# A change to a kernel

A Trainium2 kernel in raw Bass. Each change is traced through the code before it is run; then its result is given, and at the end why.

## The inputs

The reference program's inputs, by name, type and shape:

~~~text
x: float32 [4, 256, 128]
fside_16xSxS_0: float32 [16, 256, 256]
cond_64: float32 [4, 64]
mask_BxS_bk0: bool [4, 256]
mask_BxS_bf1: bool [4, 256]
L0_cond_g_in: float32 [128]
L0_cond_null_attn_bias: float32 [16]
L0_cond_Wq: float32 [128, 1024]
L0_cond_Wkv: float32 [128, 128]
L0_cond_Wo: float32 [1024, 128]
L0_cond_g_out: float32 [128]
L1_cond_g_norm: float32 [128]
L1_cond_Wq: float32 [128, 1024]
L1_cond_Wkv: float32 [128, 128]
L1_cond_q_scale: float32 [64]
L1_cond_k_scale: float32 [64]
L1_cond_null_attn_bias: float32 [16]
L1_cond_w0: float32 [1, 128]
L1_cond_b0: float32 [128]
L1_cond_g0: float32 [128]
L1_cond_w1: float32 [128, 128]
L1_cond_b1: float32 [128]
L1_cond_g1: float32 [128]
L1_cond_w2: float32 [128, 16]
L1_cond_b2: float32 [16]
L1_cond_Wout: float32 [1024, 128]
L1_cond_g_out: float32 [128]
L2_cond_wt: float32 [8, 128]
L2_cond_wg: float32 [8, 64]
L2_cond_w_gate: float32 [8, 128, 64]
L2_cond_w_up: float32 [8, 128, 64]
L2_cond_w_down: float32 [8, 64, 128]
L2_cond_sw_gate: float32 [128, 128]
L2_cond_sw_up: float32 [128, 128]
L2_cond_sw_down: float32 [128, 128]
L3_cond_wt: float32 [8, 128]
L3_cond_wg: float32 [8, 64]
L3_cond_w_gate: float32 [8, 128, 64]
L3_cond_w_up: float32 [8, 128, 64]
L3_cond_w_down: float32 [8, 64, 128]
L3_cond_sw_gate: float32 [128, 128]
L3_cond_sw_up: float32 [128, 128]
L3_cond_sw_down: float32 [128, 128]
~~~

## The kernel

This version passes the check below. Parts that the changes do not touch are left out, as marked.

~~~python
from contextlib import ExitStack
import numpy as np
import concourse.bass as bass
from concourse import mybir
F32 = mybir.dt.float32
F32R = mybir.dt.float32r
U8 = mybir.dt.uint8
ALU = mybir.AluOpType
ACT = mybir.ActivationFunctionType
AX = mybir.AxisListType
P = 128
B, N, D = 4, 256, 128
H, DH = 16, 64
INNER = H * DH
TILES = B * N // P
E, M, SM, G = 8, 64, 128, 64
EPS = 1e-5
FAR = 1e30
HALF_T = 512
EXPERT_TILES = E * M // P
DOWN_TILES = EXPERT_TILES + 1
CREDIT = 1
ANSWERS = 2 * B
STEPS = 16
PAIRS = H // 2
QKV = INNER + 2 * DH + H
KV = QKV - INNER
QUADS = [(0, 2 * g, 0) for g in range(4)] + [(1, 2 * g, kb) for g in range(4) for kb in range(2)]
NB_SLOTS, PROB_SLOTS, PT_SLOTS = 8, 8, 3
def layer_of(s):
    return s // B
def attention_order():
    items = []
    def put(at, kind, s, n=0):
        items.append((at, len(items), kind, s, n))
    for s in range(ANSWERS):
        base = STEPS * s
        first = 0.5 if s == 0 else 0.0
# ... lines 39 to 70 left out
        for u, (half, pair, kb) in enumerate(QUADS):
# ... lines 72 to 77 left out
        for half in range(2):
# ... lines 79 to 95 left out
    for n, at in enumerate((10, 17)):
# ... lines 97 to 111 left out
ORDER = attention_order()
QUADS_OF = {(half, pair + j): [u for u, (h, p, _) in enumerate(QUADS) if (h, p) == (half, pair)][-1]
            for half, pair, _ in QUADS for j in range(2)}
class Ring:
    def __init__(self, name, kinds, sem, banks):
        self.banks = banks
        self.full = sem(name + "_full")
        self.free = [sem(f"{name}_free{i}") for i in range(2)]
        self.at = {item: c for c, item in enumerate(it for it in ORDER if it[0] in kinds)}
    def bank(self, *item):
        return self.banks[self.at[item] % 2]
    def needs(self, *item):
        c = self.at[item]
        return self.free[c % 2], c // 2
    def filled(self, *item):
        return self.full, self.at[item] + 1
    def frees(self, *item):
        return self.free[self.at[item] % 2]
    def emptied(self, *item):
        c = self.at[item]
        return self.free[c % 2], c // 2 + 1
class Waits:
    def __init__(self, eng):
        self.eng, self.seen = eng, {}
    def wait_ge(self, which, value):
        if value > self.seen.get(which.name, 0):
            self.seen[which.name] = value
            self.eng.wait_ge(which, value)
class Chain:
    def __init__(self, eng, sem):
        self.eng, self.sem, self.base, self.n = eng, sem, 0, 0
    def __call__(self, instruction):
        instruction.then_inc(self.sem, 1)
        self.n += 1
        return instruction
    def settle(self):
        self.eng.wait_ge(self.sem, self.base + self.n)
    def enter(self, iteration, per_iteration):
        self.before, self.per = self.base + self.n, per_iteration
        self.base, self.n = self.before + iteration * per_iteration, 0
    def leave(self, iterations):
        assert self.n == self.per, (self.n, self.per)
        self.base, self.n = self.before + iterations * self.per, 0
def build(nc, a, out):
    with ExitStack() as ctx:
        _build(nc, ctx, a, out)
def _build(nc, ctx, a, out):
    def sb(name, shape, dt=F32):
        return ctx.enter_context(nc.sbuf_tensor("sb_" + name, shape, dt))
    def sem(name):
        return ctx.enter_context(nc.semaphore(name))
    bank = [ctx.enter_context(nc.psum_tensor(f"bank{i}", [P, 512], F32)) for i in range(8)]
    s_ring = Ring("s", ("S",), sem, bank[0:2])
    t_ring = Ring("t", ("xt", "kt", "qt", "T", "Z", "h", "ht", "table"), sem, bank[2:4])
    o_bank = bank[4:6]
    p_ring = Ring("p", ("kv", "q", "W", "NW"), sem, bank[6:8])
    ident = sb("ident", [P, P])
    x_sb = sb("x", [P, TILES, D])
    with ExitStack() as first:
        bias0 = first.enter_context(nc.sbuf_tensor("sb_bias0", [P, H, P], F32))
        bias1 = first.enter_context(nc.sbuf_tensor("sb_bias1", [P, H, N], F32))
    moe = Moe(sb, sem, bank, ident, x_sb)
    sb("rest_of_bias", [P, H * (P + N) - Moe.WEIGHT_WORDS])
    attention = ctx.enter_context(ExitStack())
    permanent = sb
    def sb(name, shape, dt=F32):
        return attention.enter_context(nc.sbuf_tensor("sb_" + name, shape, dt))
    with ExitStack() as early:
        stage = early.enter_context(nc.sbuf_tensor("sb_stage", [P, INNER + 2 * DH], F32))
        mask_u8 = early.enter_context(nc.sbuf_tensor("sb_mask_u8", [P, 2, B, N], U8))
# ... lines 182 to 206 left out
    out_r = sb("out_r", [P, 2])
    mlp_mv = sb("mlp_mv", [P, 2, 2])
    mlp_var = sb("mlp_var", [P, 2])
    mlp_r = sb("mlp_r", [P, 2])
    xn = sb("xn", [P, 2, D])
    xnT_hi = sb("xnT_hi", [P, N], F32R)
    xnT_lo = sb("xnT_lo", [P, N], F32R)
    kv = sb("kv", [P, 2, KV])
    sq_k = sb("sq_k", [P, 2, DH])
    ss_k = sb("ss_k", [P, 2])
    rk = sb("rk", [P, 2])
    kn = sb("kn", [P, 2, DH])
    k_src = sb("k_src", [P, 2, 2, 3 * DH], F32R)
    k_bd = sb("k_bd", [P, 2, 2, 2, N], F32R)
    v_a = sb("v_a", [P, 2, 2, 2, DH])
    sq = sb("sq", [P, INNER])
    ss = sb("ss", [P, 2, H])
    rq = sb("rq", [P, 2, H])
    qn = sb("qn", [P, 2, INNER])
    qT_hi = sb("qT_hi", [P, 2, PAIRS, N], F32R)
    qT_lo = sb("qT_lo", [P, 2, PAIRS, N], F32R)
    t0 = sb("t0", [P, 2, 2, H])
    low = sb("low", [P, 2, 2, H])
    total = sb("total", [P, 2, 2, H])
    below = sb("below", [P, 2, H])
    p_null = sb("p_null", [P, 2, H])
# ... lines 233 to 249 left out
    table = sq[0:H, 0:N + P]
    scratch = nc.dram_tensor("bias_table", [H, P, N + P], F32, kind="Internal").ap()
    recip_rows = nc.dram_tensor("recip_rows", [ANSWERS, 2, H, P], F32, kind="Internal").ap()
# ... lines 253 to 255 left out
    consts = sem("consts")
# ... lines 257 to 264 left out
    kv_high, kv_low = sem("kv_high"), sem("kv_low")
    q_squared, q_summed, rq_made, qn_made, q_high = (
        sem("q_squared"), sem("q_summed"), sem("rq_made"), sem("qn_made"), sem("q_high"))
    nb_made, masked, probs = sem("nb_made"), sem("masked"), sem("probs")
    v_done, o_even, o_odd = sem("v_done"), sem("o_even"), sem("o_odd")
# ... lines 270 to 279 left out
    def prob_of(s, i):
        half = i // PAIRS
        return prob[:, (STEPS * s + i) % PROB_SLOTS, :, 0:P * (half + 1)]
    def q_emptied(s, half, pair):
        return t_ring.emptied("qt", s, 2 * half + pair // 4) if layer_of(s) else p_ring.emptied("q", s, pair // 2)
    @block.sync
# ... lines 286 to 323 left out
    def _(eng):
        act = eng
        w = Waits(eng)
        act.dma_start(gain_in[:, 0:1], a["L0_cond_g_in"].rearrange("(d o) -> d o", o=1)).then_inc(loaded["wqkv0"], 16)
        act.dma_start(ident[:], a["ident"]).then_inc(loaded["ident"], 16)
        act.dma_start(null_key[:], a["null_key_rows"][0].partition_broadcast(P)).then_inc(loaded["null"], 16)
        act.dma_start(null_bias[:, 0], a["L0_cond_null_attn_bias"].partition_broadcast(P)).then_inc(loaded["null"], 16)
# ... lines 331 to 349 left out
        w.wait_ge(w_scaled, 1)
        act.activation(w_hi[0][:, 0:INNER + 2 * DH], stage[:], ACT.Copy).then_inc(w_high, 1)
        for kind, s, n in ORDER:
            lay, buf = layer_of(s), s % 2
            if kind == "xl":
                w.wait_ge(*t_ring.filled("xt", s, 0))
                act.activation(xnT_hi[:], t_ring.bank("xt", s, 0)[:, 0:N], ACT.Copy).then_inc(xn_high, 1)
            if kind == "kv":
                w.wait_ge(*p_ring.filled("kv", s, 0))
                act.activation(kv[:].rearrange("p t d -> p (t d)"), p_ring.bank("kv", s, 0)[:, 0:2 * KV], ACT.Copy)\
                    .then_inc(p_ring.frees("kv", s, 0), 1)
                if lay == 1:
                    w.wait_ge(*p_ring.emptied("kv", s, 0))
                    act.activation(sq_k[:], kv[:, :, 0:DH], ACT.Square).then_inc(k_squared, 1)
            if kind == "k_hi":
                w.wait_ge(*p_ring.emptied("kv", s, 0))
                act.activation(v_a[:, buf], kv[:, :, DH:2 * DH].unsqueeze(2).to_broadcast([P, 2, 2, DH]), ACT.Copy)\
                    .then_inc(kv_high, 1)
                w.wait_ge(kn_made, s + 1)
                act.activation(k_src[:, :, 0, DH:2 * DH], kn[:], ACT.Copy).then_inc(kv_high, 1)
            if kind == "ke":
                w.wait_ge(*t_ring.filled("kt", s, n))
                act.activation(k_bd[:, buf, :, :, n * P:n * P + P],
                               t_ring.bank("kt", s, n)[:].rearrange("p (a b k) -> p a b k", a=2, b=2), ACT.Copy)\
                    .then_inc(t_ring.frees("kt", s, n), 1)
            if kind == "q_square":
                w.wait_ge(*p_ring.filled("q", s, n))
                w.wait_ge(table_stored, 16)
                if n == 2:
                    w.wait_ge(q_summed, 2 * (s - B) + 1)
                act.activation(sq[:, n % 2 * 512:n % 2 * 512 + 512], p_ring.bank("q", s, n)[:], ACT.Square)\
                    .then_inc(q_squared, 1)
            if kind == "q_hi" and lay == 0:
                w.wait_ge(*p_ring.filled("q", s, n))
                act.activation(qT_hi[:, buf, 2 * n:2 * n + 2].rearrange("p j q -> p (j q)"),
                               p_ring.bank("q", s, n)[:], ACT.Copy).then_inc(q_high, 1)
            if kind == "q_hi" and lay == 1:
                w.wait_ge(*t_ring.filled("qt", s, n))
                t, c = divmod(n, 2)
                act.activation(qT_hi[:, buf, 4 * c:4 * c + 4, t * P:t * P + P],
                               t_ring.bank("qt", s, n)[:].rearrange("p (j q) -> p j q", j=4), ACT.Copy)\
                    .then_inc(q_high, 1)
            if kind == "exp":
                half, pair = divmod(n, PAIRS)
                p = prob_of(s, n)
                for j in range(2):
                    h = 2 * pair + j
                    w.wait_ge(masked, 2 * (STEPS * s + n) + j + 1)
                    act.activation(p[:, j], p[:, j], ACT.Exp, scale=-1.0, bias=low[:, buf, half, h:h + 1],
                                   accum_out=total[:, buf, half, h:h + 1]).then_inc(probs, 1)
            if kind == "T_hi":
                c = len(QUADS) * s + n
                w.wait_ge(*t_ring.filled("T", s, n))
                if c >= PT_SLOTS:
                    w.wait_ge(v_done, c - PT_SLOTS + 1)
                act.activation(pT[:, c % PT_SLOTS].rearrange("p j q -> p (j q)"), t_ring.bank("T", s, n)[:],
                               ACT.Copy).then_inc(t_ring.frees("T", s, n), 1)
            if kind == "O":
                half, g = divmod(n, 4)
                c = 8 * s + n
                u = g if half == 0 else 4 + 2 * g + 1
                w.wait_ge(v_done, len(QUADS) * s + u + 1)
                if s > 0:
                    w.wait_ge(*p_ring.filled("W", s - 1, half))
                src = o_bank[c % 2][0:DH].rearrange("p (j c q) -> p j c q", j=2, c=2)[:, :, 0]
                act.activation(oT[0:DH, half, 2 * g:2 * g + 2], src, ACT.Copy).then_inc(o_even, 1)
            if kind == "null_exp":
                w.wait_ge(below_made, 2 * s + n + 1)
                act.activation(p_null[:, n], below[:, n], ACT.Exp).then_inc(p_null_made, 1)
            if kind == "Ze":
                w.wait_ge(*t_ring.filled("Z", s, n))
                act.activation(zT[:, n], t_ring.bank("Z", s, n)[0:2 * H, 0:P], ACT.Copy)\
                    .then_inc(t_ring.frees("Z", s, n), 1)
            if kind == "We":
                w.wait_ge(*p_ring.filled("W", s, n))
                if s > 0:
                    w.wait_ge(answered, 2 * s - 1 + n)
                act.activation(ln_sb[:, n], p_ring.bank("W", s, n)[:, 0:D], ACT.Copy)\
                    .then_inc(p_ring.frees("W", s, n), 1)
            if kind == "NW":
                w.wait_ge(*p_ring.filled("NW", s, 0))
                act.activation(null_w[:, s], p_ring.bank("NW", s, 0)[0:H, 0:D], ACT.Copy)\
                    .then_inc(p_ring.frees("NW", s, 0), 1)
            if kind == "table_out":
                w.wait_ge(*t_ring.emptied("table", 0, 0))
                act.dma_start(scratch, table.unsqueeze(1).to_broadcast([H, P, N + P])).then_inc(table_stored, 16)
            if kind == "h_norm":
                w.wait_ge(mlp_dve, MLP_DVE_H[n])
# ... lines 438 to 440 left out
    def _(eng):
        pool = eng
        w = Waits(eng)
        w.wait_ge(consts, 1)
        for kind, s, n in ORDER:
            lay, b = layer_of(s), s % B
# ... lines 447 to 468 left out
            if kind == "cut":
# ... lines 470 to 477 left out
                if c >= NB_SLOTS:
                    w.wait_ge(masked, 2 * (c - NB_SLOTS) + 2)
                tile = ((bias0, bias1)[half] if lay == 0 else toep)[:, 2 * pair:2 * pair + 2]
                tile = tile[:, :, N - keys:N] if lay == 1 else tile
# ... lines 482 to 484 left out
            if kind == "scale":
                w.wait_ge(o_even, 8 * s + 4 * n + 4)
                w.wait_ge(o_odd, 8 * s + 4 * n + 4)
                w.wait_ge(recip_loaded, 32 * (2 * s + n) + 32)
                pool.tensor_tensor(oT[:, n], oT[:, n], r_rows[:], ALU.mult).then_inc(scaled, 1)
            if kind == "null":
                w.wait_ge(masked, 2 * (STEPS * s + PAIRS * n + PAIRS))
                pool.tensor_tensor(below[:, n], low[:, s % 2, n], t0[:, s % 2, n], ALU.subtract).then_inc(below_made, 1)
            if kind == "null_sum":
                w.wait_ge(p_null_made, 2 * s + n + 1)
# ... lines 495 to 505 left out
            if kind == "out":
# ... lines 507 to 509 left out
                pool.tensor_scalar(ln_sb[:, n], ln_sb[:, n], out_mv[:, n, 0:1], out_r[:, n:n + 1],
                                   ALU.subtract, ALU.mult).then_inc(pool_step, 1)
                w.wait_ge(pool_step, 2 * c + 1)
                pool.tensor_tensor(ln_sb[:, n], ln_sb[:, n], gain_out[:, lay], ALU.mult).then_inc(pool_step, 1)
# ... lines 514 to 519 left out
            if kind == "w1" and n == 2:
# ... lines 521 to 523 left out
                pool.tensor_tensor(stage[:, 0:INNER].rearrange("p (h d) -> p h d", d=DH),
                                   stage[:, 0:INNER].rearrange("p (h d) -> p h d", d=DH),
                                   null_k[:, 1].unsqueeze(1).to_broadcast([P, H, DH]), ALU.mult)\
                    .then_inc(null_product, 1)
            if kind == "w1" and n == 0:
                w.wait_ge(null_sum, 1)
                pool.tensor_tensor(null_s[:, 1:2], null_s[:, 0:1], minus_half[:, 0:1], ALU.pow).then_inc(null_rs, 1)
        moe.gpsimd(pool)
    @block.vector
    def _(eng):
        dve = eng
        w = Waits(eng)
        chain = Chain(dve, dve_step)
        def weight_null(layer):
            w.wait_ge(null_product, layer + 1)
            product = (prob[:, 0:2].rearrange("p a b (h d) -> p (a b h) d", d=DH) if layer == 0 else
                       stage[:, 0:INNER].rearrange("p (h d) -> p h d", d=DH))
            chain(dve.tensor_reduce(w_null[:], product, AX.X, ALU.add))
            chain.settle()
            chain(dve.tensor_copy(w_hi[layer][:, QKV - H:], w_null[:]))
            chain.settle()
            dve.tensor_tensor(w_lo[layer][:, QKV - H:], w_null[:], w_hi[layer][:, QKV - H:].bitcast(F32), ALU.subtract)\
                .then_inc(w_made, 1)
        dve.memset(minus_half[:], -0.5).then_inc(consts, 1)
        dve.memset(k_src[:].bitcast(F32), 0.0).then_inc(consts, 1)
        w.wait_ge(loaded["null"], 16 * 3)
        dve.tensor_scalar(null_k[:, 0], null_key[:], -0.125, None, ALU.mult).then_inc(null_k_made, 1)
        for kind, s, n in ORDER:
            lay, b, buf = layer_of(s), s % B, s % 2
            if kind == "stats":
                w.wait_ge(loaded["x"], 16)
                if lay == 1:
                    w.wait_ge(answered, 2 * (s - B) + 2)
                for t in range(2):
                    chain(dve.bn_stats(stats[:, t], x_sb[:, 2 * b + t]))
                chain.settle()
                for t in range(2):
# ... lines 561 to 566 left out
            if kind == "norm":
                w.wait_ge(rstd_made, s + 1)
                for t in range(2):
                    dve.tensor_scalar(xn[:, t], x_sb[:, 2 * b + t], mv[:, t, 0:1], rstd[:, t:t + 1],
                                      ALU.subtract, ALU.mult).then_inc(xn_made, 1)
            if kind == "xl":
                w.wait_ge(xn_high, s + 1)
                dve.tensor_tensor(xnT_lo[:], t_ring.bank("xt", s, 0)[:, 0:N], xnT_hi[:].bitcast(F32), ALU.subtract)\
                    .then_inc(t_ring.frees("xt", s, 0), 1)
                if s == 0:
                    w.wait_ge(w_high, 1)
                    dve.tensor_tensor(w_lo[0][:, 0:INNER + 2 * DH], stage[:],
                                      w_hi[0][:, 0:INNER + 2 * DH].bitcast(F32), ALU.subtract).then_inc(w_low, 1)
                    weight_null(0)
                    w.wait_ge(loaded["masks"], 32)
# ... lines 582 to 584 left out
            if kind == "k_norm":
                w.wait_ge(*p_ring.emptied("kv", s, 0))
                if lay == 0:
                    dve.tensor_scalar(kn[:], kv[:, :, 0:DH], -0.125, None, ALU.mult).then_inc(kn_made, 1)
                    dve.tensor_tensor(t0[:, buf], kv[:, :, 2 * DH:],
                                      null_bias[:, 0].unsqueeze(1).to_broadcast([P, 2, H]), ALU.subtract)\
                        .then_inc(dve_step, 1)
                    chain.n += 1
                else:
                    w.wait_ge(k_squared, s - B + 1)
                    chain(dve.tensor_reduce(ss_k[:], sq_k[:], AX.X, ALU.add))
                    chain.settle()
                    dve.tensor_scalar(ss_k[:], ss_k[:], 1e-24, None, ALU.max).then_inc(k_summed, 1)
            if kind == "k_hi" and lay == 1:
                w.wait_ge(rk_made, s - B + 1)
                for t in range(2):
                    ins = dve.scalar_tensor_tensor(kn[:, t], kv[:, t, 0:DH], rk[:, t:t + 1], k_gain[:],
                                                   ALU.mult, ALU.mult)
                ins.then_inc(kn_made, 1)
            if kind == "k_lo":
                w.wait_ge(kv_high, 2 * s + 2)
                dve.tensor_tensor(k_src[:, :, 1, DH:2 * DH], kn[:], k_src[:, :, 0, DH:2 * DH].bitcast(F32),
                                  ALU.subtract).then_inc(kv_low, 1)
            if kind == "q_lo" and lay == 0:
                w.wait_ge(q_high, 4 * s + n + 1)
                dve.tensor_tensor(qT_lo[:, buf, 2 * n:2 * n + 2].rearrange("p j q -> p (j q)"),
                                  p_ring.bank("q", s, n)[:],
                                  qT_hi[:, buf, 2 * n:2 * n + 2].rearrange("p j q -> p (j q)").bitcast(F32),
                                  ALU.subtract).then_inc(p_ring.frees("q", s, n), 1)
            if kind == "q_lo" and lay == 1:
                w.wait_ge(q_high, 4 * s + n + 1)
                t, c = divmod(n, 2)
                dve.tensor_tensor(qT_lo[:, buf, 4 * c:4 * c + 4, t * P:t * P + P],
                                  t_ring.bank("qt", s, n)[:].rearrange("p (j q) -> p j q", j=4),
                                  qT_hi[:, buf, 4 * c:4 * c + 4, t * P:t * P + P].bitcast(F32),
                                  ALU.subtract).then_inc(t_ring.frees("qt", s, n), 1)
            if kind == "q_sums":
                w.wait_ge(q_squared, 4 * (s - B) + 2 * n + 2)
# ... lines 623 to 625 left out
            if kind == "q_norm":
                w.wait_ge(rq_made, 2 * (s - B) + n + 1)
                for c in range(2):
                    r = rq[:, n, 8 * c:8 * c + 8].unsqueeze(2).to_broadcast([P, 8, DH])
                    dve.tensor_tensor(qn[:, n, c * 512:c * 512 + 512].rearrange("p (h d) -> p h d", d=DH),
                                      p_ring.bank("q", s, 2 * n + c)[:].rearrange("p (h d) -> p h d", d=DH), r,
                                      ALU.mult).then_inc(p_ring.frees("q", s, 2 * n + c), 1)
                chain(dve.tensor_tensor(t0[:, buf, n], kv[:, n, 2 * DH:], rq[:, n], ALU.mult))
                chain.settle()
                chain(dve.tensor_tensor(t0[:, buf, n], t0[:, buf, n], null_bias[:, 1], ALU.subtract))
            if kind == "min":
                half, pair = divmod(n, PAIRS)
                c = STEPS * s + n
                keys = P * (half + 1)
                p = prob_of(s, n)
                if pair == 0:
                    chain.settle()
                if c >= PROB_SLOTS:
                    of, i = divmod(c - PROB_SLOTS, STEPS)
                    w.wait_ge(*t_ring.filled("T", of, QUADS_OF[divmod(i, PAIRS)]))
                w.wait_ge(nb_made, c + 1)
                w.wait_ge(*s_ring.filled("S", s, n))
                for j in range(2):
                    h = 2 * pair + j
                    ins = dve.tensor_tensor_reduce(p[:, j], s_ring.bank("S", s, n)[:, j * keys:j * keys + keys],
                                                   nb[:, c % NB_SLOTS, j, 0:keys], 1.0, t0[:, buf, half, h:h + 1],
                                                   ALU.add, ALU.min, low[:, buf, half, h:h + 1])
                    ins.then_inc(masked, 1)
            if kind == "O":
                half, g = divmod(n, 4)
                c = 8 * s + n
                u = g if half == 0 else 4 + 2 * g + 1
                w.wait_ge(v_done, len(QUADS) * s + u + 1)
                if s > 0:
                    w.wait_ge(*p_ring.filled("W", s - 1, half))
                src = o_bank[c % 2][DH:P].rearrange("p (j c q) -> p j c q", j=2, c=2)[:, :, 1]
                dve.tensor_copy(oT[DH:P, half, 2 * g:2 * g + 2], src).then_inc(o_odd, 1)
            if kind == "null_recip":
                w.wait_ge(total_made, 2 * s + n + 1)
                dve.reciprocal(shares[:, n, 1], total[:, buf, n]).then_inc(recip_made, 1)
            if kind == "W_stats":
                w.wait_ge(*p_ring.emptied("W", s, n))
                dve.bn_stats(out_st[:], ln_sb[:, n]).then_inc(out_stats_made, 1)
            if kind == "W_aggr":
                w.wait_ge(out_stats_made, 2 * s + n + 1)
                dve.bn_aggr(out_mv[:, n], out_st[:]).then_inc(out_mv_made, 1)
            if kind == "h":
                w.wait_ge(loaded["mlp"], 16 * 9)
                w.wait_ge(*t_ring.filled("h", 0, n))
                flat_h = mh.rearrange("p n d -> p (n d)")
                src = t_ring.bank("h", 0, n)[:, 0:2 * D]
                if n == 0:
                    dve.tensor_copy(flat_h, src).then_inc(t_ring.frees("h", 0, n), 1)
                else:
                    dve.tensor_tensor(mh, src.rearrange("p (n d) -> p n d", d=D),
                                      mlp_rows[:, 2].unsqueeze(1).to_broadcast([P, 2, D]), ALU.add)\
                        .then_inc(t_ring.frees("h", 0, n), 1)
                w.wait_ge(*t_ring.emptied("h", 0, n))
# ... lines 684 to 689 left out
            if kind == "h_norm":
                w.wait_ge(mlp_pool, n + 1)
                for c in range(2):
                    chain(dve.tensor_scalar(mh[:, c], mh[:, c], mlp_mv[:, c, 0:1], mlp_r[:, c:c + 1],
                                            ALU.subtract, ALU.mult))
                chain.settle()
                dve.tensor_tensor(mh, mh, mlp_rows[:, n].unsqueeze(1).to_broadcast([P, 2, D]), ALU.mult)\
                    .then_inc(mlp_dve, 1)
            if kind == "h_silu":
                w.wait_ge(mlp_act, n + 1)
                chain(dve.tensor_scalar(me, me, 1.0, None, ALU.add))
                chain.settle()
                chain(dve.reciprocal(me, me))
                chain.settle()
                dve.tensor_tensor(mh, mh, me, ALU.mult).then_inc(mlp_dve, 1)
            if kind == "ht":
                w.wait_ge(*t_ring.filled("ht", 0, n))
                dve.tensor_copy(mhT, t_ring.bank("ht", 0, n)[:, 0:N]).then_inc(t_ring.frees("ht", 0, n), 1)
            if kind == "table":
                dve.memset(table[:, N:], -FAR).then_inc(consts, 1)
                w.wait_ge(*t_ring.filled("table", 0, 0))
                w.wait_ge(consts, 3)
                dve.tensor_scalar(table[:, 0:N], t_ring.bank("table", 0, 0)[0:H, 0:N], b2, None, ALU.add)\
                    .then_inc(t_ring.frees("table", 0, 0), 1)
            if kind == "w1":
                body = slice(0, INNER + 2 * DH)
                if n == 0:
                    w.wait_ge(loaded["gains"], 16 * 5)
                    w.wait_ge(loaded["wqkv1"], 32)
                    chain(dve.tensor_scalar(stage[:], stage[:], gain_in[:, 1:2], None, ALU.mult))
                    chain(dve.tensor_tensor(k_gain[:], qk_scale[:, 0], qk_scale[:, 1], ALU.mult))
                    chain(dve.tensor_tensor(null_k[:, 1], null_key[:], null_key[:], ALU.mult))
                    chain.settle()
                    chain(dve.tensor_scalar(k_gain[:], k_gain[:], -8.0, None, ALU.mult))
# ... lines 724 to 739 left out
    def _(eng):
        pe = eng
        w = Waits(eng)
        w.wait_ge(loaded["ident"], 16)
        for kind, s, n in ORDER:
            lay, buf = layer_of(s), s % 2
# ... lines 746 to 753 left out
            if kind == "xt":
                w.wait_ge(xn_made, 2 * s + 2)
                for t in range(2):
                    ins = pe.transpose(dst[:, t * P:t * P + P], xn[:, t], ident[:])
                ins.then_inc(full, 1)
            if kind == "kv":
                w.wait_ge(*t_ring.emptied("xt", s, 0))
                w.wait_ge(w_made, lay + 1)
                w.wait_ge(w_low, lay + 1)
                for t in range(2):
                    for i, (lhs, rhs) in enumerate(((xnT_hi, w_hi), (xnT_hi, w_lo), (xnT_lo, w_hi))):
                        ins = pe.matmul(dst[:, t * KV:t * KV + KV], lhs[:, t * P:t * P + P], rhs[lay][:, INNER:],
                                        start=(i == 0), stop=(i == 2))
                ins.then_inc(full, 1)
            if kind == "q" and lay == 0:
                w.wait_ge(*t_ring.emptied("xt", s, 0))
                w.wait_ge(w_low, 1)
                for j in range(2):
                    cols = slice((2 * n + j) * P, (2 * n + j) * P + P)
                    for i, (lhs, rhs) in enumerate(((w_hi, xnT_hi), (w_hi, xnT_lo), (w_lo, xnT_hi))):
                        ins = pe.matmul(dst[:, j * N:j * N + N], lhs[0][:, cols], rhs[:], start=(i == 0), stop=(i == 2))
                ins.then_inc(full, 1)
            if kind == "q" and lay == 1:
                t, c = divmod(n, 2)
                for i, (lhs, rhs) in enumerate(((xnT_hi, w_hi), (xnT_hi, w_lo), (xnT_lo, w_hi))):
                    ins = pe.matmul(dst[:], lhs[:, t * P:t * P + P], rhs[1][:, c * 512:c * 512 + 512],
                                    start=(i == 0), stop=(i == 2))
                ins.then_inc(full, 1)
            if kind == "qt":
                t, c = divmod(n, 2)
                w.wait_ge(*p_ring.emptied("q", s, n))
                for j in range(4):
                    ins = pe.transpose(dst[:, j * P:j * P + P], qn[:, t, (4 * c + j) * P:(4 * c + j) * P + P], ident[:])
                ins.then_inc(full, 1)
            if kind == "kt":
                w.wait_ge(kv_low, s + 1)
                for part in range(2):
                    for blk, first in enumerate((DH, 0)):
                        at = (2 * part + blk) * P
                        ins = pe.transpose(dst[:, at:at + P], k_src[:, n, part, first:first + P].bitcast(F32), ident[:])
                ins.then_inc(full, 1)
            if kind == "S":
                half, pair = divmod(n, PAIRS)
                c = STEPS * s + n
                if c >= 2:
                    w.wait_ge(masked, 2 * c - 2)
                w.wait_ge(*t_ring.emptied("kt", s, half))
                w.wait_ge(*q_emptied(s, half, pair))
                keys = P * (half + 1)
                dst = s_ring.bank("S", s, n)[:, 0:2 * keys]
                for i, (lhs, part) in enumerate(((qT_hi, 0), (qT_hi, 1), (qT_lo, 0))):
                    ins = pe.matmul(dst, lhs[:, buf, pair, half * P:half * P + P], k_bd[:, buf, part, :, 0:keys],
                                    start=(i == 0), stop=(i == 2))
                ins.then_inc(s_ring.full, 1)
            if kind == "T":
                half, pair, kb = QUADS[n]
                w.wait_ge(probs, 2 * (STEPS * s + PAIRS * half + pair + 2))
                for j in range(4):
                    p = prob_of(s, PAIRS * half + pair + j // 2)
                    ins = pe.transpose(dst[:, j * P:j * P + P], p[:, j % 2, kb * P:kb * P + P], ident[:])
                ins.then_inc(full, 1)
            if kind == "V":
                half, pair, kb = QUADS[n]
                c = len(QUADS) * s + n
                quad = 8 * s + 4 * half + pair // 2
                w.wait_ge(*t_ring.emptied("T", s, n))
                w.wait_ge(kv_high, 2 * s + 2)
                if kb == 0 and quad >= 2:
                    w.wait_ge(o_even, quad - 1)
                    w.wait_ge(o_odd, quad - 1)
                ins = pe.matmul(o_bank[quad % 2][:], v_a[:, buf, kb].rearrange("p c d -> p (c d)"),
                                pT[:, c % PT_SLOTS].rearrange("p j q -> p (j q)"), start=(kb == 0), stop=(kb == half))
                ins.then_inc(v_done, 1)
            if kind == "Z":
                w.wait_ge(shares_made, 2 * s + n + 1)
                pe.transpose(dst[0:2 * H, 0:P], shares[:, n].rearrange("p c h -> p (c h)"), ident[:]).then_inc(full, 1)
            if kind == "W":
                w.wait_ge(loaded["wo"], 16 * 3)
                w.wait_ge(scaled, 2 * s + n + 1)
                w.wait_ge(*p_ring.emptied("NW", lay, 0))
                for j in range(PAIRS):
                    pe.matmul(dst[:, 0:D], oT[:, n, j], wo[lay][:, j], start=(j == 0), stop=False)
                pe.matmul(dst[:, 0:D], zT[0:H, n], null_w[:, lay], start=False, stop=True).then_inc(full, 1)
            if kind == "NW":
                w.wait_ge(loaded["wo"], 16 * 3)
                for j in range(PAIRS):
                    ins = pe.matmul(dst[0:H, 0:D], null_cols[:, j], wo[s][:, j], start=(j == 0), stop=(j == PAIRS - 1))
                ins.then_inc(full, 1)
            if kind == "h":
                w.wait_ge(loaded["mlp"], 16 * 9)
                for c in range(2):
                    lhs, rhs = (pos_rows[:, c * P:c * P + P], w0b0) if n == 0 else (mhT[:, c * P:c * P + P], w1)
                    if n == 1:
                        w.wait_ge(*t_ring.emptied("ht", 0, 0))
                    ins = pe.matmul(dst[:, c * D:c * D + D], lhs, rhs, start=True, stop=True)
                ins.then_inc(full, 1)
            if kind == "ht":
                w.wait_ge(mlp_dve, MLP_DVE_SILU[n])
                for c in range(2):
                    ins = pe.transpose(dst[:, c * P:c * P + P], mh[:, c], ident[:])
                ins.then_inc(full, 1)
            if kind == "table":
                w.wait_ge(*t_ring.emptied("ht", 0, 1))
                pe.matmul(dst[0:H, 0:N], w2, mhT, start=True, stop=True).then_inc(full, 1)
        w.wait_ge(answered, 2 * ANSWERS)
        moe.tensor(pe)
MLP_DVE_VAR, MLP_DVE_H, MLP_DVE_SILU = (1, 4), (2, 5), (3, 6)
class Moe:
    WEIGHT_WORDS = 2 * (2 * DOWN_TILES * P + DOWN_TILES * D + 2 * E) + B + B * P + EXPERT_TILES * P + E * E
    def __init__(self, sb, sem, bank, ident, x_sb):
        self.bank, self.ident, self.x_sb = bank, ident, x_sb
        self.w_raw = [sb(f"moe_w{i}", [P, 2, DOWN_TILES, P]) for i in range(2)]
# ... lines 866 to 874 left out
        self.consts = sem("moe_consts")
# ... lines 876 to 899 left out
    def load(self, sp, a):
        def dma(dst, src):
            sp.dma_start(dst, src).then_inc(self.loaded, 16)
        for i, name in ((0, "L2_cond_"), (1, "L3_cond_")):
            for n, which in enumerate(("gate", "up")):
# ... lines 905 to 917 left out
    N_LOADS = 12 + 4 + 3
    def scalar(self, act):
        bank = self.bank
        for layer in range(2):
            if layer == 0:
                for c in range(2):
                    act.wait_ge(self.x_turned, c + 1)
                    act.activation(self.xT_hi[:, c * 512:c * 512 + 512], bank[c][:], ACT.Copy).then_inc(self.x_hi, 1)
            else:
                act.wait_ge(self.added, 2 + CREDIT)
                act.activation(self.xT_hi[:], self.xT[:], ACT.Copy).then_inc(self.x_hi, 2)
            if layer == 0:
                act.wait_ge(self.loaded, 16 * self.N_LOADS)
                act.activation(self.w_hi[0][:], self.w_raw[0][:], ACT.Copy).then_inc(self.w_hi_done, 1)
            act.wait_ge(self.shifted, layer + 1)
            act.activation(self.score[:], self.score[:], ACT.Exp, scale=0.5).then_inc(self.exps, 1)
            if layer == 0:
                act.activation(self.w_hi[1][:], self.w_raw[1][:], ACT.Copy).then_inc(self.w_hi_done, 1)
            with act.Fori(2 * layer, 2 * layer + 2) as v:
                for m in range(DOWN_TILES):
# ... lines 938 to 940 left out
        for c in range(2):
            act.wait_ge(self.out_turned, c + 1)
            act.activation(self.leak[:, c], bank[c][:], ACT.Copy).then_inc(self.out_ready, 1)
    def prepare(self, dve, chain):
        dve.wait_ge(self.loaded, 16 * self.N_LOADS)
        dve.tensor_copy(self.g_rep[:], self.gT[:].unsqueeze(2).to_broadcast([G, B, P])).then_inc(self.consts, 1)
        dve.tensor_copy(self.sel[:], self.sel_raw[:]).then_inc(self.consts, 1)
    def vector(self, dve, chain):
        bank, score, red = self.bank, self.score, self.red
        def over(x):
            return x.unsqueeze(2).to_broadcast([P, TILES, E])
        def weights_low(layer):
            dve.wait_ge(self.w_hi_done, layer + 1)
            dve.tensor_tensor(self.w_lo[layer][:], self.w_raw[layer][:], self.w_hi[layer][:].bitcast(F32),
                              ALU.subtract).then_inc(self.w_ready, 1)
        for layer in range(2):
            if layer == 0:
# ... lines 958 to 972 left out
            chain.settle()
            dve.tensor_tensor(score[:], lg, over(red[:]), ALU.subtract).then_inc(self.shifted, 1)
            dve.wait_ge(self.exps, layer + 1)
            chain(dve.tensor_reduce(red[:], score[:], AX.X, ALU.add))
# ... lines 977 to 1034 left out
    def gpsimd(self, pool):
        pass
    def tensor(self, pe):
        bank, ident = self.bank, self.ident
        for layer in range(2):
            if layer == 0:
# ... lines 1041 to 1044 left out
                pe.wait_ge(self.x_copied, 2)
                pe.wait_ge(self.consts, 2)
            else:
                pe.wait_ge(self.added, 2 + CREDIT)
# ... lines 1049 to 1062 left out
            with pe.Fori(2 * layer, 2 * layer + 2) as v:
                cols = bass.ds((v - 2 * layer) * HALF_T, HALF_T)
                def down(m):
                    pe.wait_ge(self.hidden, v * DOWN_TILES + m + 1 + CREDIT)
                    if m == 0:
                        pe.wait_ge(self.added, v + CREDIT)
                    return pe.matmul(bank[0][:], self.w_down[layer][:, m], self.hid[:, m], start=(m == 0),
                                     stop=(m == DOWN_TILES - 1))
                for m in range(DOWN_TILES):
                    pe.wait_ge(self.hidden, v * DOWN_TILES + max(m - 1, 0) + CREDIT)
                    for n, (base, ready) in enumerate(((4, self.gate), (6, self.up))):
# ... lines 1074 to 1076 left out
                        pe.matmul(dst, w_hi, self.xT_lo[:, cols], start=False, stop=False)
                        pe.matmul(dst, w_lo, self.xT_hi[:, cols], start=False, stop=True).then_inc(ready, 1)
                    if m < EXPERT_TILES:
                        pe.matmul(bank[2 + m % 2][:], self.sel[:, m], self.wT[:, cols], start=True, stop=True)\
# ... lines 1081 to 1089 left out
    def store(self, sp, out, stored):
        for c in range(2):
            sp.wait_ge(self.out_ready, c + 1)
            sp.dma_start(out.rearrange("(c t p) d -> c p t d", p=P, t=4)[c],
                         self.leak[:, c].rearrange("p (t d) -> p t d", d=D)).then_inc(stored, 16)
        sp.wait_ge(stored, 32)
# ... lines 1096 to 1112 left out
def kernel(**inputs):
# ... lines 1114 to 1143 left out
    aps = {n: nc.dram_tensor("in_" + n, v.shape, mybir.dt.from_np(v.dtype), kind="ExternalInput").ap()
           for n, v in arrays.items()}
    out = nc.dram_tensor("out", (B * N, D), F32, kind="ExternalOutput").ap()
# ... lines 1147 to 1150 left out
~~~

## The check

Each version is built for the chip and then run in the instruction-level simulator with its race detector on. The run must end, and the outputs must be finite and agree with the reference within bounds. A version can fail by a data race, a semaphore race, a deadlock, NaN or inf, wrong values, a read of memory that it has not written, or a refusal by the build. The simulator fills memory that was never written with NaN and refuses most reads of bytes that still belong to an earlier tile.

## Change 1, to the kernel above

~~~diff
--- before.py
+++ after.py
@@ -161,9 +161,9 @@
     def sem(name):
         return ctx.enter_context(nc.semaphore(name))
     bank = [ctx.enter_context(nc.psum_tensor(f"bank{i}", [P, 512], F32)) for i in range(8)]
-    s_ring = Ring("s", ("S",), sem, bank[0:2])
-    t_ring = Ring("t", ("xt", "kt", "qt", "T", "Z", "h", "ht", "table"), sem, bank[2:4])
-    o_bank = bank[4:6]
+    s_banks, s_done = bank[0:3], sem("s_done")
+    t_ring = Ring("t", ("xt", "kt", "qt", "T", "Z", "h", "ht", "table"), sem, bank[3:5])
+    o_bank = bank[5]
     p_ring = Ring("p", ("kv", "q", "W", "NW"), sem, bank[6:8])
     ident = sb("ident", [P, P])
     x_sb = sb("x", [P, TILES, D])
@@ -216,8 +216,8 @@
     ss_k = sb("ss_k", [P, 2])
     rk = sb("rk", [P, 2])
     kn = sb("kn", [P, 2, DH])
-    k_src = sb("k_src", [P, 2, 2, 3 * DH], F32R)
-    k_bd = sb("k_bd", [P, 2, 2, 2, N], F32R)
+    k_src = sb("k_src", [P, 2, 2, 2, DH], F32R)
+    kT = sb("kT", [P, 2, 2, N], F32R)
     v_a = sb("v_a", [P, 2, 2, 2, DH])
     sq = sb("sq", [P, INNER])
     ss = sb("ss", [P, 2, H])
@@ -366,11 +366,12 @@
                 act.activation(v_a[:, buf], kv[:, :, DH:2 * DH].unsqueeze(2).to_broadcast([P, 2, 2, DH]), ACT.Copy)\
                     .then_inc(kv_high, 1)
                 w.wait_ge(kn_made, s + 1)
-                act.activation(k_src[:, :, 0, DH:2 * DH], kn[:], ACT.Copy).then_inc(kv_high, 1)
+                act.activation(k_src[:, :, 0], kn[:].unsqueeze(2).to_broadcast([P, 2, 2, DH]), ACT.Copy)\
+                    .then_inc(kv_high, 1)
             if kind == "ke":
                 w.wait_ge(*t_ring.filled("kt", s, n))
-                act.activation(k_bd[:, buf, :, :, n * P:n * P + P],
-                               t_ring.bank("kt", s, n)[:].rearrange("p (a b k) -> p a b k", a=2, b=2), ACT.Copy)\
+                act.activation(kT[:, buf, :, n * P:n * P + P],
+                               t_ring.bank("kt", s, n)[:, 0:2 * P].rearrange("p (a k) -> p a k", a=2), ACT.Copy)\
                     .then_inc(t_ring.frees("kt", s, n), 1)
             if kind == "q_square":
                 w.wait_ge(*p_ring.filled("q", s, n))
@@ -411,7 +412,7 @@
                 w.wait_ge(v_done, len(QUADS) * s + u + 1)
                 if s > 0:
                     w.wait_ge(*p_ring.filled("W", s - 1, half))
-                src = o_bank[c % 2][0:DH].rearrange("p (j c q) -> p j c q", j=2, c=2)[:, :, 0]
+                src = o_bank[0:DH].rearrange("p (j c q) -> p j c q", j=2, c=2)[:, :, 0]
                 act.activation(oT[0:DH, half, 2 * g:2 * g + 2], src, ACT.Copy).then_inc(o_even, 1)
             if kind == "null_exp":
                 w.wait_ge(below_made, 2 * s + n + 1)
@@ -545,7 +546,6 @@
             dve.tensor_tensor(w_lo[layer][:, QKV - H:], w_null[:], w_hi[layer][:, QKV - H:].bitcast(F32), ALU.subtract)\
                 .then_inc(w_made, 1)
         dve.memset(minus_half[:], -0.5).then_inc(consts, 1)
-        dve.memset(k_src[:].bitcast(F32), 0.0).then_inc(consts, 1)
         w.wait_ge(loaded["null"], 16 * 3)
         dve.tensor_scalar(null_k[:, 0], null_key[:], -0.125, None, ALU.mult).then_inc(null_k_made, 1)
         for kind, s, n in ORDER:
@@ -603,8 +603,8 @@
                 ins.then_inc(kn_made, 1)
             if kind == "k_lo":
                 w.wait_ge(kv_high, 2 * s + 2)
-                dve.tensor_tensor(k_src[:, :, 1, DH:2 * DH], kn[:], k_src[:, :, 0, DH:2 * DH].bitcast(F32),
-                                  ALU.subtract).then_inc(kv_low, 1)
+                dve.tensor_tensor(k_src[:, :, 1], kn[:].unsqueeze(2).to_broadcast([P, 2, 2, DH]),
+                                  k_src[:, :, 0].bitcast(F32), ALU.subtract).then_inc(kv_low, 1)
             if kind == "q_lo" and lay == 0:
                 w.wait_ge(q_high, 4 * s + n + 1)
                 dve.tensor_tensor(qT_lo[:, buf, 2 * n:2 * n + 2].rearrange("p j q -> p (j q)"),
@@ -644,10 +644,10 @@
                     of, i = divmod(c - PROB_SLOTS, STEPS)
                     w.wait_ge(*t_ring.filled("T", of, QUADS_OF[divmod(i, PAIRS)]))
                 w.wait_ge(nb_made, c + 1)
-                w.wait_ge(*s_ring.filled("S", s, n))
+                w.wait_ge(s_done, c + 1)
                 for j in range(2):
                     h = 2 * pair + j
-                    ins = dve.tensor_tensor_reduce(p[:, j], s_ring.bank("S", s, n)[:, j * keys:j * keys + keys],
+                    ins = dve.tensor_tensor_reduce(p[:, j], s_banks[(2 * c + j) % 3][:, 0:keys],
                                                    nb[:, c % NB_SLOTS, j, 0:keys], 1.0, t0[:, buf, half, h:h + 1],
                                                    ALU.add, ALU.min, low[:, buf, half, h:h + 1])
                     ins.then_inc(masked, 1)
@@ -658,7 +658,7 @@
                 w.wait_ge(v_done, len(QUADS) * s + u + 1)
                 if s > 0:
                     w.wait_ge(*p_ring.filled("W", s - 1, half))
-                src = o_bank[c % 2][DH:P].rearrange("p (j c q) -> p j c q", j=2, c=2)[:, :, 1]
+                src = o_bank[DH:P].rearrange("p (j c q) -> p j c q", j=2, c=2)[:, :, 1]
                 dve.tensor_copy(oT[DH:P, half, 2 * g:2 * g + 2], src).then_inc(o_odd, 1)
             if kind == "null_recip":
                 w.wait_ge(total_made, 2 * s + n + 1)
@@ -788,23 +788,23 @@
             if kind == "kt":
                 w.wait_ge(kv_low, s + 1)
                 for part in range(2):
-                    for blk, first in enumerate((DH, 0)):
-                        at = (2 * part + blk) * P
-                        ins = pe.transpose(dst[:, at:at + P], k_src[:, n, part, first:first + P].bitcast(F32), ident[:])
+                    ins = pe.transpose(dst[:, part * P:part * P + P],
+                                       k_src[:, n, part].rearrange("p c d -> p (c d)").bitcast(F32), ident[:])
                 ins.then_inc(full, 1)
             if kind == "S":
                 half, pair = divmod(n, PAIRS)
                 c = STEPS * s + n
                 if c >= 2:
-                    w.wait_ge(masked, 2 * c - 2)
+                    w.wait_ge(masked, 2 * c - 1)
                 w.wait_ge(*t_ring.emptied("kt", s, half))
                 w.wait_ge(*q_emptied(s, half, pair))
                 keys = P * (half + 1)
-                dst = s_ring.bank("S", s, n)[:, 0:2 * keys]
                 for i, (lhs, part) in enumerate(((qT_hi, 0), (qT_hi, 1), (qT_lo, 0))):
-                    ins = pe.matmul(dst, lhs[:, buf, pair, half * P:half * P + P], k_bd[:, buf, part, :, 0:keys],
-                                    start=(i == 0), stop=(i == 2))
-                ins.then_inc(s_ring.full, 1)
+                    for j in range(2):
+                        rows = slice(j * DH, j * DH + DH)
+                        ins = pe.matmul(s_banks[(2 * c + j) % 3][:, 0:keys], lhs[rows, buf, pair, half * P:half * P + P],
+                                        kT[rows, buf, part, 0:keys], start=(i == 0), stop=(i == 2))
+                ins.then_inc(s_done, 1)
             if kind == "T":
                 half, pair, kb = QUADS[n]
                 w.wait_ge(probs, 2 * (STEPS * s + PAIRS * half + pair + 2))
@@ -818,10 +818,10 @@
                 quad = 8 * s + 4 * half + pair // 2
                 w.wait_ge(*t_ring.emptied("T", s, n))
                 w.wait_ge(kv_high, 2 * s + 2)
-                if kb == 0 and quad >= 2:
-                    w.wait_ge(o_even, quad - 1)
-                    w.wait_ge(o_odd, quad - 1)
-                ins = pe.matmul(o_bank[quad % 2][:], v_a[:, buf, kb].rearrange("p c d -> p (c d)"),
+                if kb == 0 and quad >= 1:
+                    w.wait_ge(o_even, quad)
+                    w.wait_ge(o_odd, quad)
+                ins = pe.matmul(o_bank[:], v_a[:, buf, kb].rearrange("p c d -> p (c d)"),
                                 pT[:, c % PT_SLOTS].rearrange("p j q -> p (j q)"), start=(kb == 0), stop=(kb == half))
                 ins.then_inc(v_done, 1)
             if kind == "Z":
~~~

### Trace

1. Hunks in order.
- PSUM split: `s_banks` = banks 0-2 with semaphore `s_done`; `t_ring` moves to banks 3-4; `o_bank` is bank 5 alone; `p_ring` stays on 6-7.
- `k_src` becomes [P,2,2,2,DH]; `k_bd` is replaced by `kT` [P,2,2,N].
- ScalarE `k_hi` and `ke` write the new shapes.
- ScalarE `O` reads the single bank.
- The `k_src` memset is removed, with its `consts` increment.
- VectorE `k_lo` writes both copies.
- VectorE `min` waits on `s_done` and reads `s_banks[(2 * c + j) % 3]`; VectorE `O` reads bank 5.
- TensorE `kt` does one transpose per part.
- TensorE `S` uses row halves, three banks and `masked >= 2 * c - 1`.
- TensorE `V` waits for `o_even` and `o_odd` at `quad`.

2. Keys: is every byte of `k_src` written before it is read, now that the memset is gone? `k_hi` writes `k_src[:, :, 0]`, shape [P,2,2,DH], from `kn[:].unsqueeze(2)` broadcast to the same shape. `k_lo` writes part 1 after `kv_high >= 2s+2`. `kt` waits `kv_low >= s+1`, which follows both. Each transpose takes [P, 128], so PSUM rows 0-63 and 64-127 both hold the key's 64 dimensions. Columns 0-255 of the t bank are written and `ke` reads 0:2*P. No byte is left out.

3. Is `kT` good for `S`? For s=0, n=0: half 0, keys 128. j=0 multiplies rows 0-63 of `qT_hi` by rows 0-63 of `kT`; j=1 does the same with rows 64-127. The operands share a start partition, 0 or 64. The sum is hi·hi + hi·lo + lo·hi per head, which is what the block-diagonal zeros gave before. For half 1, `keys` is 256 fp32 columns, 1 KiB of a 2 KiB bank. The numbers are right.

4. Row tiles: j=0 and j=1 matmuls can run together in different row groups. The Trainium skill's PSUM page says two row tiles must not write one bank at once. Within one c, the banks are `(2c)%3` and `(2c+1)%3`, always different. Each bank sees one open accumulation group, so `start` does not clear another's bits. The increment sits on the last matmul, and the tensor engine page states that matmuls complete in program order, so `s_done` covers j=0 too.

5. Reuse of the three banks. Element e = 2c+j uses bank e%3, so it overwrites element e-3. For c, the elements are 2c and 2c+1, which overwrite 2c-3 and 2c-2. Element 2c-2 is read when `masked` reaches 2c-1.
- c=2: banks 1, 2; displaced elements 1 and 2; wait `masked >= 3`. Correct.
- c=16: elements 32, 33 displace 29, 30; wait 31. Correct.
- Last c=127: elements 254, 255 displace 251, 252; wait 253. Correct.
- c=1: elements 2, 3 use banks 2 and 0; element 3 displaces element 0, so `masked >= 1` is needed. The guard reads `if c >= 2:`, so no wait is issued at c=1.

6. Does another line order c=1 after the read of bank 0? Before `S` at c=1, PE waits on `t_ring.emptied("kt", 0, 0)` and on `q_emptied(0, 0, 1)`, which is `p_ring.emptied("q", 0, 0)`. Both are already met for c=0 with the same values, so `Waits` drops them. VectorE `min` at c=0 waits only for `nb_made >= 1` and `s_done >= 1`; then it reads bank 0 for j=0, keys 0:128. PE's j=1 matmuls at c=1 write bank 0, columns 0:128, over the same partitions. The first `T` waits for `probs >= 4`, hence needs c=1 itself and cannot stand between. The order list is left out, so some other PE item between the two `S` items is not excluded, but the printed PE waits for `probs`, `shares_made` and `scaled` need c=1 first. This leaves bank 0 written by PE and read by VectorE with nothing ordering them. The PSUM page calls such a pairing a collision.

7. The removed memset carried `.then_inc(consts, 1)`. Remaining printed increments: `minus_half` (1) and `memset(table[:, N:], -FAR)` (2). VectorE's `table` item keeps `w.wait_ge(consts, 3)`. Pool's wait for 1 is met by `minus_half`. With only printed increments the count stops at 2 and VectorE waits for ever at `table`. A further increment in unseen lines is possible, but the three original ones match the constant exactly.

8. Which is met earlier on VectorE? `table` follows the position MLP, whose items are placed by `enumerate((10, 17))` on a scale of 16 steps per answer. The table is written to `scratch`; layer 0's `cut` reads `bias0`/`bias1`, while layer 1's reads `toep`. `q_square`, which waits `table_stored`, appears beside layer-1 counts such as `q_summed, 2 * (s - B) + 1`. So `table` appears to come after step 17, while `min` for c=0 belongs to the opening steps. The loading of the biases is left out, so this placement is an inference.

9. `O` and `V` on one bank: quad 1 waits `o_even >= 1` and `o_odd >= 1`, quad 63 waits 63; `kb == 1` continues the same group. VectorE and ScalarE read different partition halves, thus different quadrants of bank 5. For s>0, `O` waits for `W(s-1, half)` to be filled; whether that PE item precedes the next quad's `V` depends on the order lines, which are left out.

10. Weighing: two faults stand. The missing wait at c=1 leaves bank 0 unordered between TensorE and VectorE on any schedule, in the first attention steps. The `consts` wait for 3 would hang later in the first answers, at the `table` item. The forecast is a data race in PSUM, with a deadlock as the alternative if the table comes before the first `min`.

Verdict before the run: it fails with a data race (chance of passing: 3 in 100).

### Result

The version failed with a data race.

~~~text
PsumBankConflict: PSUM bank conflict (core 0): PE WRITE(bank0) and the earlier PE WRITE(bank0) both use PSUM bank 0, partitions 0-31, and nothing orders them: the earlier instruction is PE instruction #41 and engine PE is only synchronized with PE instructions through #34. PSUM collision: two Tensor Engine matmuls from different row tiles (stationary operands at SBUF partitions 0 and 64, tiling mode 64x128) write the same PSUM bank quadrant (partitions 0-127 and 0-127) without ordering. The PE array runs different row tiles of one tiling mode concurrently; on trn2 this is NRT error 1004 (PSUM_COLLISION) at 4 or more fp32 columns per matmul and silently wrong sums at 1-2 columns.
Prior Instruction I-3628 :  PE Matmult out=[dt.float32@bank0_set:[[512, 128], [1, 128]]] in=[dt.float32r@sb_kT_set:[[1024, 64], [1, 128]], dt.float32r@sb_qT_lo_set:[[4096, 64], [1, 128]]] start_tensor_calc=False stop_tensor_calc=True tile_size=(64, 128) tile_position=(0, 0) 
Current Instruction I-3631 :  PE Matmult out=[dt.float32@bank0_set:[[512, 128], [1, 128]]] in=[dt.float32r@sb_kT_set+65536:[[1024, 64], [1, 128]], dt.float32r@sb_qT_hi_set+262400:[[4096, 64], [1, 128]]] start_tensor_calc=True stop_tensor_calc=False tile_size=(64, 128) tile_position=(64, 0) 
~~~

## Trying a fix

Step 5's missing wait is the fault: I-3628 closes c=0, j=0 at position (0, 0); I-3631 starts c=1, j=1 at (64, 0), both on bank0. `if c >= 2:` must admit c=1. Step 7's `consts` count must also drop to 2.

~~~diff
--- before.py
+++ after.py
@@ -709,5 +709,5 @@
                 dve.memset(table[:, N:], -FAR).then_inc(consts, 1)
                 w.wait_ge(*t_ring.filled("table", 0, 0))
-                w.wait_ge(consts, 3)
+                w.wait_ge(consts, 2)
                 dve.tensor_scalar(table[:, 0:N], t_ring.bank("table", 0, 0)[0:H, 0:N], b2, None, ALU.add)\
                     .then_inc(t_ring.frees("table", 0, 0), 1)
@@ -795,5 +795,5 @@
                 half, pair = divmod(n, PAIRS)
                 c = STEPS * s + n
-                if c >= 2:
+                if c >= 1:
                     w.wait_ge(masked, 2 * c - 1)
                 w.wait_ge(*t_ring.emptied("kt", s, half))
~~~

At c=1 TensorE now waits for `masked >= 1`. VectorE gives it after `s_done >= 1`, so both the read of bank 0 and the other row tile's matmuls are finished. The two printed `consts` increments meet the wait for 2. The remaining risk is a deadlock: `V` with one `o_bank` waits for an `O` that needs an earlier answer's `W`, and that order is left out. A pass is somewhat more likely than not. Chance of passing: 70 in 100.

The patched version passed the check.

The pass confirms that with both edits the check finds no race and no deadlock; no run tested either edit alone, and the patched version was not run on a chip. The wait at c=1 cures the fault and keeps the change. It also orders a little that the fault does not need: the matmuls into bank 2 at c=1, which reuse nothing, wait for `masked >= 1` too.

## Why change 1 failed

The deciding rule, in the Trainium skill's PSUM page, is that different row tiles of one tiling mode may not write one bank quadrant unordered. In the old kernel c = 1 used the unused second bank, and each matmul took all 128 rows. The rule for `consts` is that a wait may ask for no more than the increments that can come.

A chip could be harmed: VectorE's c = 0 read of bank 0 is also unordered against the c = 1 writes, and the PSUM page measures such overlap as error 1004 with wrong data. Whether this PE pair itself overlaps on silicon is not run.

The trace in hindsight. Step 5 decided it, and it holds: the guard omits the wait that c = 1 needs. The collision in steps 6 and 10, however, was TensorE against VectorE; the message names two TensorE writes. Step 4 compared row tiles only "Within one c" and so missed the pair across c = 0 and c = 1. The unordered read is still real.

Step 7's count is supported by the printed lines, and the patched version passes with a wait for 2. The hang itself was not run, since the race was reported first and the patch mended both places at once. Step 6 says that `min` at c=0 waits only for `nb_made` and `s_done`; it also runs `chain.settle()`, since `pair` is 0. That waits for VectorE's own increments and does not hold back TensorE, so the conclusion stands. Steps 6, 8 and 9 leaned on the left-out order. The passing run settles step 9's doubt in the simulator only.

To carry over. When the number of banks in a PSUM ring, or the number taken per trip, changes, recompute the first trip that reuses a bank, not only the wait value. When matmuls are split into row tiles, check bank sharing across successive trips as well as within one. When an instruction that increments a semaphore is removed, recount the increments that are left and lower each wait that they can no longer meet.
